# A change to a kernel

A Trainium2 kernel in Tile for eight cores. Each change is traced through the code before it is run; then its result is given, and at the end why.

## The inputs

From the reference program:

~~~python
kernel_name = 'mk_decoder_preln_d1_seqx_r4_8493af'
~~~

The reference program's inputs, by name, type and shape, before any split over the cores:

~~~text
x: bfloat16 [4, 512, 512]
ctx_1024: bfloat16 [4, 512, 256]
L0_attn_w_q: bfloat16 [512, 512]
L0_attn_w_k: bfloat16 [512, 512]
L0_attn_w_v: bfloat16 [512, 512]
L0_attn_w_o: bfloat16 [512, 512]
L0_xattn_in_proj_w: bfloat16 [512, 256]
L0_xattn_conv_w: bfloat16 [512, 4]
L0_xattn_conv_b: bfloat16 [512]
L0_xattn_x_proj_w: bfloat16 [48, 512]
L0_xattn_dt_proj_w: bfloat16 [512, 16]
L0_xattn_dt_proj_b: bfloat16 [512]
L0_xattn_A_log: bfloat16 [512, 16]
L0_xattn_D: bfloat16 [512]
L0_ffn_router_w: bfloat16 [8, 512]
L0_ffn_w_gate: bfloat16 [8, 352, 512]
L0_ffn_w_up: bfloat16 [8, 352, 512]
L0_ffn_w_down: bfloat16 [8, 512, 352]
~~~

## The kernel

This version passes the check below. Parts that the changes do not touch are left out, as marked.

~~~python
import numpy as np
import ml_dtypes
import concourse.bass as bass
from concourse import mybir
from concourse.libnrt import PhysicalAddress, get_dma_mask_from_physical, logical_to_physical_core_id
F32 = mybir.dt.float32
BF = mybir.dt.bfloat16
ACT = mybir.ActivationFunctionType
OP = mybir.AluOpType
AX = mybir.AxisListType
MAGIC = 12582912.0
NEG = -1e30
ALL = ("core_a", "core_b", "hbm")
def input_shard_spec():
    b = ("core_a", "core_b")
    return {
        "x": (b, None, None),
        "ctx_1024": (b, None, None),
        "L0_ffn_w_gate": (ALL, None, None),
        "L0_ffn_w_up": (ALL, None, None),
        "L0_ffn_w_down": (ALL, None, None),
    }
C_ID, C_M, C_OWN, C_OTH, C_BLK, C_TRI, C_IOT, C_W = 0, 128, 384, 1408, 1664, 1668, 1796, 1924
DENSE = 2
CAP = 64
def _route(arm, rank):
    phys = logical_to_physical_core_id(arm.logical - arm.logical % 8 + rank, arm.node_id_4)
    pa = PhysicalAddress.from_phys(phys)
    return pa.pnc, pa.rid, get_dma_mask_from_physical(arm.pa.phys, phys)
# ... lines 30 to 47 left out
def kernel(tc, ins, outs):
    nc = tc.nc
    V, S, T, G, Q = nc.vector, nc.scalar, nc.tensor, nc.gpsimd, nc.sync
# ... lines 51 to 58 left out
    with contextlib.ExitStack() as st:
        sb = st.enter_context(tc.tile_pool(name="sb", bufs=1))
        wk = st.enter_context(tc.tile_pool(name="wk", bufs=2))
        mm = st.enter_context(tc.tile_pool(name="mm", bufs=3, space=bass.MemoryType.PSUM))
        db = st.enter_context(tc.tile_pool(name="db", bufs=2, space=bass.MemoryType.PSUM))
        ya = st.enter_context(tc.tile_pool(name="ya", bufs=1, space=bass.MemoryType.PSUM))
        def ps(shape=(128, 512), dt=F32):
            return mm.tile(list(shape), dt, name="mmt", tag="mm")
        def fs(shape=(128, 512), dt=F32):
            return db.tile(list(shape), dt, name="pf", tag="db")
        def fy(a, shape=(128, 512), dt=F32):
            return ya.tile(list(shape), dt, name="pfy", tag=f"y{a % 2}")
        cst = sb.tile([128, C_W], BF, name="cst")
        ID = cst[:, C_ID:C_ID + 128]
        MSK = cst[:, C_M:C_M + 256]
        ones_f = sb.tile([128, 128], F32, name="ones_f")
        G.memset(ones_f[:], 1.0)
        def after(a, b, sync=False):
            kind = mybir.DependencyClass.Sync if sync else mybir.DependencyClass.NoSync
            tc.add_manual_dep(a.ins, b.ins.name, mybir.DependencyInfo(kind, mybir.DependencyReason.DATA), reason="order")
        cx = sb.tile([128, 4, 256], BF, name="cx", tag="cxt")
        S.dma_start(out=cx[:], in_=ctx[0].rearrange("(a p) d -> p a d", p=128))
        S.dma_start(out=cst[:, 0:128], in_=table[0, :, 0:128])
        wown = sb.tile([128, 2, 512], BF, name="wown", tag="wown")
# ... lines 83 to 85 left out
        ip = sb.tile([128, 2, 2, 256], BF, name="ip", tag="ipt")
# ... lines 87 to 89 left out
        cw = sb.tile([128, 2, 2, 4], BF, name="cw")
# ... lines 91 to 93 left out
        xs = sb.tile([128, 2, 2, 512], BF, name="xs")
# ... lines 95 to 97 left out
        vec = sb.tile([128, 8], BF, name="vec")
        def vload(col, name, k):
            v = ins[name][:].rearrange("(j k p) -> p j k", j=2, k=2)
            with nc.allow_non_contiguous_dma("small vectors"):
                Q.dma_start(out=vec[:, col:col + 2], in_=v[:, :, bass.ds(k, 1)].rearrange("p j k -> p (j k)"))
# ... lines 103 to 106 left out
        xp = sb.tile([48, 2, 2, 128], BF, name="xp")
# ... lines 108 to 110 left out
        dtw = sb.tile([128, 2, 16], BF, name="dtw")
        Q.dma_start(out=dtw[:], in_=ins["L0_xattn_dt_proj_w"][:, :].rearrange("(j k p) d -> p j k d", j=2, k=2)[:, :, bass.ds(hb_s, 1), :])
        al = sb.tile([128, 2, 16], BF, name="al")
        Q.dma_start(out=al[:], in_=ins["L0_xattn_A_log"][:, :].rearrange("(j k p) d -> p j k d", j=2, k=2)[:, :, bass.ds(hb_s, 1), :])
        Q.dma_start(out=cst[:, 128:C_W], in_=table[bass.ds(hb_s, 1), :, 128:C_W].rearrange("a p w -> p (a w)"))
        wg = sb.tile([128, 3, 512], BF, name="wg", tag="wgt")
        wu = sb.tile([128, 3, 512], BF, name="wu", tag="wut")
# ... lines 118 to 120 left out
        wd = sb.tile([128, 4, 352], BF, name="wd", tag="wdt")
        Q.dma_start(out=wd[:], in_=ins["L0_ffn_w_down"][0].rearrange("(a p) i -> p a i", p=128))
        rw = sb.tile([8, 512], BF, name="rw")
        Q.dma_start(out=rw[:], in_=ins["L0_ffn_router_w"][:, :])
        wab_all = sb.tile([128, 8, 2], F32, name="wab_all")
        wt_all = sb.tile([128, 8, 1024], BF, name="wt_all")
        ex_all = nc.dram_tensor("ex_all", [8, 128, 4352], BF)
        grec = [sb.tile([128, 256], BF, name=f"grec{i}") for i in range(2)]
# ... lines 129 to 132 left out
        wabs = sb.tile([128, 2], F32, name="wabs")
        wsum = sb.tile([128, 4], F32, name="wsum")
        G.memset(wsum[:], 0.0)
        wm = sb.tile([128, 4], F32, name="wm")
        thr = sb.tile([128, 4], F32, name="thr")
        tq = sb.tile([128, 2, 512], BF, name="tq", tag="tqx")
        wT = sb.tile([128, 2, 4, 128], BF, name="wT")
        vecf = sb.tile([128, 8], F32, name="vecf")
        ctxT = sb.tile([128, 2, 512], BF, name="ctxT", tag="cth")
        ipT = sb.tile([128, 2, 4, 128], BF, name="ipT", tag="iph")
        xz = sb.tile([128, 4, 515], BF, name="xz", tag="xz")
        G.memset(xz[:, :, 0:3], 0.0)
        u = sb.tile([128, 4, 512], BF, name="u", tag="ux1")
        xpT = sb.tile([128, 4, 48], BF, name="xpT")
        dtT = sb.tile([16, 2, 128], BF, name="dtT")
        xd = sb.tile([48, 512], BF, name="xd")
        cs = nc.dram_tensor("c_scratch", [16, 512], BF)
        Cb = sb.tile([128, 16, 512], BF, name="Cb", tag="big16")
        Bt = sb.tile([128, 4, 16], BF, name="Bt")
        du = sb.tile([128, 2, 512], BF, name="du", tag="dut")
        duT = sb.tile([128, 4, 2, 128], BF, name="duT")
        A = sb.tile([128, 2, 16], F32, name="A")
        st6 = sb.tile([128, 4, 6], F32, name="st6")
        mv = sb.tile([128, 4, 2], F32, name="mv")
        xc = sb.tile([128, 4, 512], F32, name="xc", tag="f8")
        amax = sb.tile([128, 4], F32, name="amax")
        rstd = sb.tile([128, 4], F32, name="rstd")
        esc = sb.tile([128, 1], F32, name="esc")
        lim = sb.tile([1, 1], F32, name="lim")
        fb = sb.tile([128, 1], F32, name="fb")
        dgD = sb.tile([128, 2, 128], BF, name="dgD")
        dgc = wk.tile([128, 4, 4, 128], BF, name="dgc", tag="pT")
        dgcs = [dgc[:, a, :, :] for a in range(4)]
        def rsqrt(dst, var_ap, n, nm):
            t = sb.tile([128, n], F32, name=nm + "_t")
            e = sb.tile([128, n], F32, name=nm + "_e")
            G.memset(e[:], -0.5)
            V.tensor_scalar(out=t[:], in0=var_ap, scalar1=1e-5, scalar2=None, op0=OP.add)
            G.tensor_tensor(out=dst, in0=t[:], in1=e[:], op=OP.pow)
        def weight_mean():
            for m in range(2):
                pr = slice(64 * m, 64 * m + 64)
                V.tensor_reduce(out=wsum[pr, m:4:2], in_=wab_all[pr].rearrange("p r i -> p i r"), axis=AX.X, op=OP.add)
            pw = ps()
            T.matmul(pw[:, 0:4], lhsT=ones_f[:], rhs=wsum[:], start=True, stop=True)
            V.tensor_copy(vecf[:], vec[:])
            V.tensor_scalar(out=wm[:], in0=pw[:, 0:4], scalar1=1.0 / 262144.0, scalar2=1e-5, op0=OP.mult, op1=OP.max)
            for m in range(2):
                sl = slice(64 * m, 64 * m + 64)
                V.tensor_scalar(out=thr[sl, 0:2], in0=wm[sl, m:4:2], scalar1=0.5, scalar2=None, op0=OP.mult)
            V.tensor_scalar(out=thr[:, 2:4], in0=thr[:, 0:2], scalar1=-1.0, scalar2=None, op0=OP.mult)
        def ternary(i):
            pos = wk.tile([128, 512], BF, name="pos", tag="pos")
            V.tensor_scalar(out=pos[:], in0=wown[:, i, :], scalar1=thr[:, i:i + 1], scalar2=None, op0=OP.is_gt)
            V.scalar_tensor_tensor(out=tq[:, i, :], in0=wown[:, i, :], scalar=thr[:, 2 + i:3 + i], in1=pos[:], op0=OP.is_lt, op1=OP.subtract)
        def ternary_t(i):
            pt = ps((128, 512), BF)
            for eb in range(4):
                T.transpose(pt[:, eb * 128:(eb + 1) * 128], tq[:, i, eb * 128:(eb + 1) * 128], ID)
            return S.copy(out=wT[:, i, :, :].rearrange("p b c -> p (b c)"), in_=pt[:])
        ID_f = sb.tile([128, 128], F32, name="ID_f")
        warm = sb.tile([128, 1], F32, name="warm")
        def table_load(func):
            S.activation(out=warm[:], in_=ones_f[:, 0:1], func=func)
        def proj_in(a):
            p = fs()
            for d in range(2):
                T.matmul(p[:], lhsT=ipT[:, d, a, :], rhs=ctxT[:, d, :], start=d == 0, stop=d == 1)
            S.copy(out=xz[:, a, 3:515], in_=p[:])
        def conv_w(a):
            with tc.high_priority():
                G.tensor_tensor(out=dgcs[a], in0=ID.unsqueeze(1).to_broadcast([128, 4, 128]), in1=cw[:, a // 2, a % 2, :].unsqueeze(2).to_broadcast([128, 4, 128]), op=OP.mult)
        def conv(a):
            p = fy(a)
            for jj in range(4):
                T.matmul(p[:], lhsT=dgcs[a][:, jj, :], rhs=xz[:, a, jj:jj + 512], start=jj == 0, stop=jj == 3)
            cbc = (a // 2) + 2 * (a % 2)
            S.activation(out=u[:, a, :], in_=p[:], func=ACT.Silu, bias=vecf[:, cbc:cbc + 1])
        def ln(s):
            xin = xs[:, s // 2, s % 2, :]
            V.bn_stats(out=st6[:, s, :], in_=xin)
        def ln_mean(s):
            V.bn_aggr(out=mv[:, s, :], in_=st6[:, s, :])
        def ln_center(s):
            V.tensor_scalar(out=xc[:, s, :], in0=xs[:, s // 2, s % 2, :], scalar1=mv[:, s, 0:1], scalar2=None, op0=OP.subtract)
        def ln_peak(s):
            V.tensor_reduce(out=amax[:, s:s + 1], in_=xc[:, s, :], axis=AX.X, op=OP.max, apply_absolute_value=True)
        exT = sb.tile([128, 4352], BF, name="exT", tag="e9")
# ... lines 221 to 224 left out
        rT = sb.tile([128, 4, 8], BF, name="rT")
        def expert_t(lo, hi):
            for c in range(lo, hi):
                pool_, tag = (ya, "av") if c < 2 else (ya, f"y{c % 2}") if c < 4 else (mm, "mm") if c < 7 else (ya, "av") if c % 2 else (mm, "mm")
                if c == 11:
                    p = pool_.tile([128, 4, 8], BF, name="pe", tag=tag)
# ... lines 231 to 233 left out
                elif c < 8:
                    src, dst, hb = (wg, gT, c) if c < 4 else (wu, uT, c - 4)
                    p = pool_.tile([128, 352], BF, name="pe", tag=tag)
# ... lines 237 to 240 left out
                else:
                    ib = c - 8
                    n = 128 if ib < 2 else 96
                    p = pool_.tile([128, 512], BF, name="pe", tag=tag)
# ... lines 245 to 247 left out
        ENG = mybir.EngineType
        with tc.manual_schedule(engines={ENG.DVE, ENG.Activation, ENG.PE}):
# ... lines 250 to 284 left out
            conv(2)
            p = fs((128, 4, 48), BF)
            for a in range(4):
                T.transpose(p[:, a, :], xp[:, a // 2, a % 2, :], ID[0:48, 0:48])
            S.copy(out=xpT[:], in_=p[:])
            p = fs((16, 2, 128), BF)
            for j in range(2):
                T.transpose(p[:, j, :], dtw[:, j, :], ID)
            S.copy(out=dtT[:], in_=p[:])
            expert_t(0, 1)
            conv(3)
# ... lines 296 to 310 left out
            for j in range(2):
                G.tensor_scalar(out=dgD[:, j, :], in0=ID, scalar1=vecf[:, 6 + j:7 + j], scalar2=1.0, op0=OP.mult, op1=OP.mult)
            p = fs((48, 512))
            for a in range(4):
                T.matmul(p[:], lhsT=xpT[:, a, :], rhs=u[:, a, :], start=a == 0, stop=a == 3)
            S.copy(out=xd[:], in_=p[:])
            Q.dma_start(out=cs[:, :], in_=xd[32:48, :])
            cb_dma = []
            for lo, hi in ((0, 3), (3, 16)):
                cb_dma.append(Q.dma_start(out=Cb[:, lo:hi, :].rearrange("p n l -> p (n l)"), in_=cs[lo:hi, :].rearrange("n l -> (n l)").partition_broadcast(128)))
            after(cb_dma[1], wt_last, sync=True)
            expert_t(1, 2)
            pd = [fs() for _ in range(2)]
            for j in range(2):
                T.matmul(pd[j][:], lhsT=dtT[:, j, :], rhs=xd[0:16, :], start=True, stop=True)
            delta = sb.tile([128, 2, 512], F32, name="delta", tag="xz")
# ... lines 327 to 330 left out
            pB = ya.tile([128, 4, 16], F32, name="pB", tag="av")
            for tb in range(4):
                for a in range(4):
                    T.matmul(pB[:, tb, :], lhsT=u[:, a, tb * 128:(tb + 1) * 128], rhs=xpT[:, a, 16:32], start=a == 0, stop=a == 3)
            S.copy(out=Bt[:], in_=pB[:])
            expert_t(2, 7)
            G.tensor_copy(ID_f[:], ID)
            G.tensor_copy(fb[:], MSK[:, 128:129])
        wtv = wt_all[:].rearrange("p r (i e m c) -> p r i e m c", i=2, e=4, m=2)
        def WT(m, eb):
            return wtv[:, :, m // 2, eb, m % 2, :]
        def WQK(m, eb, ob):
            return wqk[:, m, eb, 2 * ob:2 * ob + 2, :].rearrange("p r c -> p (r c)")
        IDb4 = ID.unsqueeze(1).to_broadcast([128, 4, 128])
        negm = sb.tile([128, 2, 16], BF, name="negm")
        qz = sb.tile([128, 4, 2, 4, 128], BF, name="qz", tag="q9")
        G.memset(qz[:].rearrange("p a b c d -> p (a b c d)"), 0.0)
        xqk = sb.tile([128, 4352], BF, name="xqk", tag="x9")
        kT = xqk[:, 2048:4096].rearrange("p (a b) -> p a b", a=4)
        va = sb.tile([128, 4, 16, 33], BF, name="va", tag="vat")
        G.memset(va[:, :, :, 32:33].rearrange("p a b c -> p (a b c)"), 1.0)
        sq = sb.tile([128, 4, 6, 128], BF, name="sq", tag="sq")
        qT = sb.tile([128, 4, 2, 128], BF, name="qT", tag="qon")
        am = sb.tile([128, 4], F32, name="am")
        sc = sb.tile([128, 4], F32, name="sc")
        isx = sb.tile([128, 4], F32, name="isx")
        xq = kT
        xqT = xqk[:, 0:2048].rearrange("p (a b c) -> p a b c", a=4, b=4)
        wqk = sb.tile([128, 2, 4, 8, 64], BF, name="wqk", tag="w9")
        BLK = cst[:, C_BLK:C_BLK + 4]
        nm = sb.tile([128, 2], BF, name="nm")
        bd = sb.tile([1, 2], F32, name="bd")
        flag = sb.tile([1, 1], mybir.dt.int32, name="flag")
        st2 = sb.tile([128, 2, 6], F32, name="st2")
        mv2 = sb.tile([128, 2, 2], F32, name="mv2")
        rs2 = sb.tile([128, 2], F32, name="rs2")
        nb2 = sb.tile([128, 2], F32, name="nb2")
        gx = sb.tile([128, 4, 512], F32, name="gx", tag="f8")
        gate, x2 = gx[:, 0:2, :], gx[:, 2:4, :]
        yps = [ya.tile([128, 512], F32, name=f"y{j}", tag=f"y{j}") for j in range(2)]
        dgBs, dAs, pbs, hs, hcs = {}, {}, {}, {}, {}
        tmp, ont = {}, {}
        def inputs(j):
            V.tensor_tensor(out=du[:, j, :], in0=delta[:, j, :], in1=u[:, 2 * j, :], op=OP.mult)
            p = fs((128, 4, 128), BF)
            for tb in range(4):
                T.transpose(p[:, tb, :], du[:, j, tb * 128:(tb + 1) * 128], ID)
            S.copy(out=duT[:, :, j, :], in_=p[:])
        def decay(k):
            n, j = k // 2, k % 2
            dAs[k] = wk.tile([128, 512], F32, name="dA", tag="dA", bufs=6)
            S.activation(out=dAs[k][:], in_=delta[:, j, :], func=ACT.Exp, scale=A[:, j, n:n + 1])
        def diag_b(n):
            dgBs[n] = wk.tile([128, 4, 128], BF, name="dgB", tag="dgB")
            G.tensor_tensor(out=dgBs[n][:], in0=IDb4, in1=Bt[:, :, n:n + 1].to_broadcast([128, 4, 128]), op=OP.mult)
        def drive(k):
            n, j = k // 2, k % 2
            pbs[k] = db.tile([128, 512], F32, name="pb", tag="db")
            for tb in range(4):
                T.matmul(pbs[k][:, tb * 128:(tb + 1) * 128], lhsT=duT[:, tb, j, :], rhs=dgBs[n][:, tb, :], start=True, stop=True)
        def run(k):
            hs[k] = wk.tile([128, 512], BF, name="h", tag="h", bufs=5)
            V.tensor_tensor_scan(out=hs[k][:], data0=dAs.pop(k)[:], data1=pbs.pop(k)[:], initial=0.0, op0=OP.mult, op1=OP.add)
        ON_V = (0, 2, 4, 6, 7, 8, 9, 14, 20, 26, 30, 31)
        def contract(k):
            hcs[k] = wk.tile([128, 512], BF, name="hc", tag="hc", bufs=4)
            (V if k in ON_V else G).tensor_tensor(out=hcs[k][:], in0=hs.pop(k)[:], in1=Cb[:, k // 2, :], op=OP.mult)
        def accumulate(k):
            T.matmul(yps[k % 2][:], lhsT=ID, rhs=hcs.pop(k)[:], start=False, stop=k // 2 == 15)
        def quant_x(s):
            t = wk.tile([128, 512], F32, name="qt", tag="qt")
            V.tensor_scalar(out=t[:], in0=xc[:, s, :], scalar1=sc[:, s:s + 1], scalar2=MAGIC, op0=OP.mult, op1=OP.add)
            V.tensor_scalar(out=xq[:, s, :], in0=t[:], scalar1=MAGIC, scalar2=isx[:, s:s + 1], op0=OP.subtract, op1=OP.mult)
            p = ps((128, 4, 128), BF)
            for eb in range(4):
                T.transpose(p[:, eb, :], xq[:, s, eb * 128:(eb + 1) * 128], ID)
            S.copy(out=xqT[:, :, s, :], in_=p[:])
        def proj_q(ob):
            p = ps((128, 2, 128))
            for eb in range(4):
                T.matmul(p[:], lhsT=WQK(0, eb, ob), rhs=xqT[:, eb, 0:4:2, :], start=eb == 0, stop=eb == 3)
            S.copy(out=qT[:, ob, :, :], in_=p[:])
            S.activation(out=sq[:, ob, 0:2, :], in_=p[:], func=ACT.Square)
        def spread_q(ob):
            for h in range(4):
                pr = slice(32 * h, 32 * h + 32)
                V.tensor_copy(qz[pr, ob, :, h, :], qT[pr, ob, :, :])
        def proj_k(ob):
            p = ps()
            for eb in range(4):
                T.matmul(p[:], lhsT=WQK(1, eb, ob), rhs=xqT[:, eb, :, :], start=eb == 0, stop=eb == 3)
            S.copy(out=kT[:, ob, :], in_=p[:])
            if ob == 3:
                S.activation(out=sq[:, ob, 2:6, :].rearrange("p a b -> p (a b)"), in_=p[:], func=ACT.Square)
            else:
                G.tensor_tensor(out=sq[:, ob, 2:6, :].rearrange("p a b -> p (a b)"), in0=kT[:, ob, :], in1=kT[:, ob, :], op=OP.mult)
        def proj_v(s):
            p = ps()
            for eb in range(4):
                T.matmul(p[:], lhsT=xqT[:, eb, s, :], rhs=WT(2, eb), start=eb == 0, stop=eb == 3)
            S.copy(out=va[:, s, :, 0:32], in_=p[:].rearrange("p (h d) -> p h d", d=32))
        def norms():
            p = tmp["pn"] = ps((128, 32, 4))
            for ob in range(4):
                for t in range(8):
                    T.matmul(p[:, 16 * (t // 4) + 4 * ob + t % 4, :], lhsT=sq[:, ob, t % 2 if t < 4 else t - 2, :], rhs=BLK, start=True, stop=True)
        def norm_max():
            V.tensor_reduce(out=nm[:], in_=tmp["pn"][:].rearrange("p (g a) b -> p g (a b)", g=2), axis=AX.X, op=OP.max)
        def norm_row():
            p = tmp["pr"] = ps((1, 2, 128))
            for a in range(2):
                T.matmul(p[:, a, :], lhsT=nm[:, a:a + 1], rhs=ID, start=True, stop=True)
        def scales():
            V.scalar_tensor_tensor(out=esc[:], in0=wm[:, 0:1], scalar=float(1.0 / np.sqrt(32.0).astype(np.float32)), in1=wm[:, 1:2], op0=OP.mult, op1=OP.mult)
            V.tensor_tensor(out=lim[:], in0=esc[0:1, :], in1=esc[0:1, :], op=OP.mult)
            V.reciprocal(out=lim[:], in_=lim[:])
            V.tensor_scalar(out=lim[:], in0=lim[:], scalar1=3600.0, scalar2=None, op0=OP.mult)
        def bound():
            V.tensor_reduce(out=bd[:], in_=tmp["pr"][:], axis=AX.X, op=OP.max)
            V.scalar_tensor_tensor(out=flag[:], in0=bd[:, 0:1], scalar=bd[:, 1:2], in1=lim[:], op0=OP.mult, op1=OP.is_ge)
        def maxima():
            rv = nc.values_load(flag[0:1, 0:1], engines=(ENG.PE, ENG.DVE), min_val=0, max_val=1)
            with tc.If(rv > 0):
                for j in range(2):
                    if j == 0:
                        for h2 in range(8):
                            p = ps((128, 2, 256))
                            T.matmul(p[:], lhsT=ID, rhs=MSK.unsqueeze(1).to_broadcast([128, 2, 256]), start=True, stop=False, skip_group_check=True)
                            for q in range(2):
                                h = 2 * h2 + q
                                T.matmul(p[:, q, :], lhsT=qz[:, h // 4, 0, h % 4, :], rhs=kT[:, h // 4, 0:256], start=False, stop=q == 1, skip_group_check=True)
                            V.tensor_reduce(out=negm[:, 0, 2 * h2:2 * h2 + 2], in_=p[:], axis=AX.X, op=OP.max, negate=True)
                    else:
                        for h in range(16):
                            p = ps()
                            T.matmul(p[:], lhsT=qz[:, h // 4, 1, h % 4, :], rhs=kT[:, h // 4, :], start=True, stop=False, skip_group_check=True)
                            T.matmul(p[:, 256:512], lhsT=ID, rhs=MSK, start=False, stop=True, skip_group_check=True)
                            V.tensor_reduce(out=negm[:, 1, h:h + 1], in_=p[:], axis=AX.X, op=OP.max, negate=True)
        def score(j, ob, kb):
            nkb = 2 + 2 * j
            if kb == 0:
                tmp["pT", j, ob] = wk.tile([128, 4, 4, 128], BF, name="pT", tag="pT")
            p = ps((128, 4, 128))
            msk = kb - (nkb - 2)
            T.matmul(p[:], lhsT=kT[:, ob, kb * 128:(kb + 1) * 128], rhs=qz[:, ob, j, :, :], start=True, stop=False, skip_group_check=True)
            if msk == 0:
                T.matmul(p[:], lhsT=MSK[:, 0:128], rhs=IDb4, start=False, stop=False, skip_group_check=True)
            for h4 in range(4):
                T.matmul(p[:, h4, :], lhsT=negm[:, j, 4 * ob + h4:4 * ob + h4 + 1].to_broadcast([128, 128]), rhs=ID, start=False, stop=h4 == 3, skip_group_check=True)
            bias = dict(bias=fb[:]) if msk == 1 else {}
            S.activation(out=tmp["pT", j, ob][:, kb, :, :], in_=p[:], func=ACT.Exp, scale=esc[:], **bias)
        def mix(j, ob):
            nkb = 2 + 2 * j
            half, o2 = ob // 2, ob % 2
            if o2 == 0:
                tmp["av"] = ya.tile([128, 8, 33], F32, name="av", tag="av")
            pT = tmp.pop(("pT", j, ob))
            for h4 in range(4):
                for kb in range(nkb):
                    T.matmul(tmp["av"][:, o2 * 4 + h4, :], lhsT=pT[:, kb, h4, :], rhs=va[:, kb, ob * 4 + h4, :], start=kb == 0, stop=kb == nkb - 1)
            if o2 == 1:
                avs = tmp["avs", j, half] = wk.tile([128, 8, 33], F32, name="avs", tag="avs")
                S.copy(out=avs[:], in_=tmp["av"][:])
        def fin(j, half):
            if half == 0:
                ont[j] = sb.tile([128, 16, 32], F32, name=f"on{j}", tag="qon")
            avs = tmp["avs", j, half]
            rec = wk.tile([128, 8], F32, name="rec", tag="rec")
            V.reciprocal(out=rec[:], in_=avs[:, :, 32])
            V.tensor_tensor(out=ont[j][:, half * 8:half * 8 + 8, :], in0=avs[:, :, 0:32], in1=rec[:].unsqueeze(2).to_broadcast([128, 8, 32]), op=OP.mult)
        def quant(j):
            onf = ont[j][:].rearrange("p h d -> p (h d)")
            oa = tmp["oa", j] = sb.tile([128, 4], F32, name=f"oa{j}")
# ... lines 504 to 509 left out
            t = wk.tile([128, 512], F32, name="qt", tag="qt")
            V.tensor_scalar(out=t[:], in0=onf, scalar1=oa[:, 2:3], scalar2=MAGIC, op0=OP.mult, op1=OP.add)
            ai = tmp["ai", j] = wk.tile([128, 512], BF, name="ai", tag="ai")
            V.tensor_scalar(out=ai[:], in0=t[:], scalar1=MAGIC, scalar2=None, op0=OP.subtract)
        def turn(j):
            p = ps((128, 4, 128), BF)
            for eb in range(4):
                T.transpose(p[:, eb, :], tmp["ai", j][:, eb * 128:(eb + 1) * 128], ID)
            aT = tmp["aT", j] = wk.tile([128, 4, 128], BF, name="aT", tag="aT")
            S.copy(out=aT[:], in_=p[:])
        def project(j):
            p = tmp["po", j] = ps()
            for eb in range(4):
                T.matmul(p[:], lhsT=tmp["aT", j][:, eb, :], rhs=WT(3, eb), start=eb == 0, stop=eb == 3)
        def residual(j):
            if j == 0:
                tmp["x1"] = sb.tile([128, 2, 512], F32, name="x1", tag="ux1")[:]
            x1 = tmp["x1"]
            V.scalar_tensor_tensor(out=x1[:, j, :], in0=tmp["po", j][:], scalar=tmp["oa", j][:, 3:4], in1=xs[:, j, 0, :], op0=OP.mult, op1=OP.add)
            V.bn_stats(out=st2[:, j, :], in_=x1[:, j, :])
            V.bn_aggr(out=mv2[:, j, :], in_=st2[:, j, :])
            rsqrt(rs2[:, j:j + 1], mv2[:, j, 1:2], 1, f"r2{j}")
        def shift(j):
            V.scalar_tensor_tensor(out=nb2[:, j:j + 1], in0=mv2[:, j, 0:1], scalar=-1.0, in1=rs2[:, j:j + 1], op0=OP.mult, op1=OP.mult)
        def gates():
            for j in range(2):
                S.activation(out=gate[:, j, :], in_=tmp["x1"][:, j, :], func=ACT.Silu, scale=rs2[:, j:j + 1], bias=nb2[:, j:j + 1])
        def preload():
            table_load(ACT.Silu)
        gsb2 = sb.tile([128, 2, 2, 256], BF, name="gsb", tag="ipt")
        gsb = [gsb2[:, i, :, :] for i in range(2)]
        gsend2 = sb.tile([128, 2, 2, 128], BF, name="gsend", tag="cxt")
        x3s = sb.tile([128, 2, 512], BF, name="x3", tag="tqx")
        SELP = [cst[:, C_OTH + k * 128:C_OTH + (k + 1) * 128] for k in range(2)]
        SELO = [cst[:, C_OWN + k * 128:C_OWN + (k + 1) * 128] for k in range(2)]
        st3 = sb.tile([128, 2, 6], F32, name="st3")
        mv3 = sb.tile([128, 2, 2], F32, name="mv3")
        rs3 = sb.tile([128, 2], F32, name="rs3")
        hT2 = sb.tile([128, 2, 4, 128], BF, name="hT", tag="cth")
        hTs = [hT2[:, i, :, :] for i in range(2)]
        cbcs = []
        comb = sb.tile([128, 2, 8], BF, name="comb")
        th, lg, srt, ex, ge = (sb.tile([128, 2, 8], F32, name=n) for n in ("th", "lg", "srt", "ex", "ge"))
        mkb = sb.tile([128, 2, 8], BF, name="mkb")
        posm = sb.tile([128, 2, 8], F32, name="posm")
        zz = sb.tile([128, 2, 4], F32, name="zz")
        def fsx(i, shape=(128, 512), dt=F32):
            return fs(shape, dt)
        def gated(i):
            for je in range(2):
                V.tensor_tensor(out=gsb[i][:, je, :], in0=yps[je][:, 256 * i:256 * i + 256], in1=gate[:, je, 256 * i:256 * i + 256], op=OP.mult)
        def carry(i):
            p = tmp["px", i] = fs() if i else ya.tile([128, 512], F32, name="px", tag="av")
            T.matmul(p[:], lhsT=ID_f[:], rhs=tmp["x1"][:, i, :], start=True, stop=False, skip_group_check=True)
        def exchange(i):
            gsend = gsend2[:, i, :, :]
            p = fsx(i, (128, 2, 128))
            for je in range(2):
                for k in range(2):
                    T.matmul(p[:, je, :], lhsT=gsb[i][:, je, k * 128:(k + 1) * 128], rhs=SELP[k], start=k == 0, stop=k == 1)
            S.copy(out=gsend, in_=p[:])
            for arm in tc.SwitchCoreId([ENG.Pool], n=256):
                pnc, rid, mask = _route(arm, (arm.logical % 8) ^ 1)
# ... lines 573 to 578 left out
            for je in range(2):
                for k in range(2):
                    c0 = je * 256 + k * 128
                    T.matmul(p[:, c0:c0 + 128], lhsT=gsb[i][:, je, k * 128:(k + 1) * 128], rhs=SELO[k], start=False, stop=False, skip_group_check=True)
        def receive(i):
            p = tmp["px", i]
            for je in range(2):
                for k in range(2):
                    c0 = je * 256 + k * 128
                    T.matmul(p[:, c0:c0 + 128], lhsT=SELP[k], rhs=grec[i][:, je * 128:(je + 1) * 128], start=False, stop=(je == 1 and k == 1), skip_group_check=True)
        def stats3(i):
            V.bn_stats(out=st3[:, i, :], in_=tmp["px", i][:])
            V.bn_aggr(out=mv3[:, i, :], in_=st3[:, i, :])
            rsqrt(rs3[:, i:i + 1], mv3[:, i, 1:2], 1, f"r3{i}")
        def keep_warm(n):
            p = ps()
            for _ in range(n):
                T.matmul(p[:], lhsT=ID, rhs=Cb[:, 0, :], start=True, stop=True)
        def norm3(i):
            if i == 0:
                tmp["h3"] = sb.tile([128, 2, 512], BF, name="h3", tag="iph")
            V.tensor_scalar(out=tmp["h3"][:, i, :], in0=tmp["px", i][:], scalar1=mv3[:, i, 0:1], scalar2=rs3[:, i:i + 1], op0=OP.subtract, op1=OP.mult)
        def keep_x2(i):
            S.copy(out=x2[:, i, :], in_=tmp["px", i][:])
        def turn3(i):
            h3 = tmp["h3"][:, i, :]
            p = fsx(i, (128, 4, 128), BF)
            for hb in range(4):
                T.transpose(p[:, hb, :], h3[:, hb * 128:(hb + 1) * 128], ID)
            S.copy(out=hTs[i], in_=p[:])
        def logits(i):
            p = tmp["plg", i] = fsx(i, (128, 8))
            for hb in range(4):
                T.matmul(p[:], lhsT=hTs[i][:, hb, :], rhs=rT[:, hb, :], start=hb == 0, stop=hb == 3)
        def route_a(i):
            V.tensor_copy(lg[:, i, :], tmp["plg", i][:])
            V.max(out=srt[:, i, :], in_=lg[:, i, :])
            V.tensor_scalar(out=ex[:, i, :], in0=lg[:, i, :], scalar1=srt[:, i, 0:1], scalar2=None, op0=OP.subtract)
            S.activation(out=th[:, i, :], in_=ex[:, i, :], func=ACT.Tanh, scale=0.5)
            V.tensor_scalar(out=mkb[:, i, :], in0=lg[:, i, :], scalar1=srt[:, i, 1:2], scalar2=None, op0=OP.is_ge)
        def route_b(i):
            V.tensor_scalar(out=ex[:, i, :], in0=th[:, i, :], scalar1=-1.0, scalar2=1.0, op0=OP.mult, op1=OP.add)
            V.reciprocal(out=ex[:, i, :], in_=ex[:, i, :])
            V.scalar_tensor_tensor(out=ex[:, i, :], in0=th[:, i, :], scalar=1.0, in1=ex[:, i, :], op0=OP.add, op1=OP.mult)
            V.tensor_tensor(out=ge[:, i, :], in0=mkb[:, i, :], in1=ex[:, i, :], op=OP.mult)
            V.tensor_reduce(out=zz[:, i, 0:1], in_=ex[:, i, :], axis=AX.X, op=OP.add)
            V.tensor_reduce(out=zz[:, i, 1:2], in_=ge[:, i, :], axis=AX.X, op=OP.add)
            V.scalar_tensor_tensor(out=zz[:, i, 2:3], in0=zz[:, i, 0:1], scalar=1e-20, in1=zz[:, i, 1:2], op0=OP.mult, op1=OP.add)
            V.reciprocal(out=zz[:, i, 3:4], in_=zz[:, i, 2:3])
            V.tensor_scalar(out=comb[:, i, :], in0=ge[:, i, :], scalar1=zz[:, i, 3:4], scalar2=None, op0=OP.mult)
        def route_c(i):
            if i == 0:
                cbc = sb.tile([128, 2, DENSE, 128], BF, name="cbc", tag="vat")
                cbcs.extend(cbc[:, j, :, :] for j in range(2))
            p = fsx(i, (128, DENSE, 128))
            for e in range(DENSE):
                T.matmul(p[:, e, :], lhsT=comb[:, i, e:e + 1].to_broadcast([128, 128]), rhs=ID, start=True, stop=True)
            S.copy(out=cbcs[i], in_=p[:])
        NS = 8 - DENSE
        TRI = cst[:, C_TRI:C_TRI + 128]
        full = sb.tile([1, 1], mybir.dt.int32, name="full")
        most = sb.tile([1, 1], F32, name="most")
        def count(i):
            p = tmp["pc", i] = ya.tile([128, 8], F32, name="pc", tag="av")
            T.matmul(p[:], lhsT=TRI, rhs=mkb[:, i, :], start=True, stop=True)
        def place(i, rnd=0):
            if i == 0:
                tmp["pl", rnd] = sb.tile([128, NS, 2, CAP], BF, name=f"pl{rnd}", tag="wdt")
            if rnd == 0:
                V.tensor_tensor(out=posm[:, i, :], in0=tmp["pc", i][:], in1=mkb[:, i, :], op=OP.mult)
            V.tensor_tensor(out=tmp["pl", rnd][:, :, i, :], in0=posm[:, i, DENSE:8].unsqueeze(2).to_broadcast([128, NS, CAP]),
                            in1=cst[:, C_IOT + CAP * rnd:C_IOT + CAP * rnd + CAP].unsqueeze(1).to_broadcast([128, NS, CAP]), op=OP.is_equal)
        def crowded():
            p = ya.tile([1, 16], F32, name="pf", tag="av")
            T.matmul(p[:], lhsT=TRI[:, 127:128], rhs=mkb[:].rearrange("p a b -> p (a b)"), start=True, stop=True)
            V.tensor_reduce(out=most[:], in_=p[:], axis=AX.X, op=OP.max)
            V.tensor_scalar(out=full[:], in0=most[:], scalar1=CAP + 0.5, scalar2=None, op0=OP.is_gt)
        def place_w(i, rnd=0):
            if i == 0:
                tmp["pw", rnd] = sb.tile([128, NS, 2, CAP], BF, name=f"pw{rnd}", tag="wut")
            V.tensor_tensor(out=tmp["pw", rnd][:, :, i, :], in0=tmp["pl", rnd][:, :, i, :], in1=comb[:, i, DENSE:8].unsqueeze(2).to_broadcast([128, NS, CAP]), op=OP.mult)
        def place_z(rnd=0):
            t = tmp["pt", rnd] = sb.tile([128, NS, 2, 128], BF, name=f"pt{rnd}", tag="ux1" if rnd else "wgt")
            for i in range(2):
                (V if rnd else G).memset(t[CAP * (1 - i):CAP * (1 - i) + CAP, :, i, :], 0.0)
        def place_t(rnd=0):
            t = tmp["pt", rnd]
            for lo in range(0, NS, 4):
                n = min(4, NS - lo)
                p = fs((128, n, 128), BF)
                for q in range(n):
                    T.transpose(p[:, q, :], tmp["pw", rnd][:, lo + q, :, :].rearrange("p i s -> p (i s)"), ID)
                for i in range(2):
                    pr = slice(CAP * i, CAP * i + CAP)
                    S.copy(out=t[pr, lo:lo + n, i, :], in_=p[pr])
        exw, accs, a2s = {}, {}, {}
        ring, turns = {}, {"sg": 0, "a1": 3, "a2": 6}
        def slot(tag, n):
            if not ring:
                ring[0] = sb.tile([128, 8, 3, 128], BF, name="moe", tag="sq")
            c = ring[tag] = ring.get(tag, -1) + 1
            return ring[0][:, turns[tag] + c % n, :, :]
        def load(e):
            exw[e] = sb.tile([128, 4352], BF, name=f"exw{e}", tag=("exa", "exb", "exc", "w9", "e9", "q9", "x9", "big16")[e])[:]
            Q.dma_start(out=exw[e], in_=ex_all[e, :, :])
        def gate_up(i, e, xin=None):
            xin = hTs[i] if xin is None else xin
            pgu = [ps((128, 3, 128)) for _ in range(2)]
            for w in range(2):
                for ib in range(3):
                    for hb in range(4):
                        c0 = w * 1408 + hb * 352 + ib * 128
                        T.matmul(pgu[w][:, ib, :], lhsT=exw[e][:, c0:c0 + 128], rhs=xin[:, hb, :], start=hb == 0, stop=hb == 3)
            sg = slot("sg", 3)
            S.activation(out=sg, in_=pgu[0][:], func=ACT.Silu)
            a2s[i, e] = pgu[1], sg
        def mul(i, e, a1=None):
            pu, sg = a2s.pop((i, e))
            a1 = a2s[i, e] = slot("a1", 3) if a1 is None else a1
            V.tensor_tensor(out=a1, in0=pu[:], in1=sg, op=OP.mult)
        def weigh(i, e):
            a1 = a2s.pop((i, e))
            if i and "keep" not in tmp:
                tmp["keep"] = sb.tile([128, 2, 3, 128], BF, name="a2k", tag="dut")
            a2 = a2s[i, e] = tmp["keep"][:, e, :, :] if i else slot("a2", 2)
            V.tensor_tensor(out=a2, in0=a1, in1=cbcs[i][:, e:e + 1, :].to_broadcast([128, 3, 128]), op=OP.mult)
        def down(i, e, first=False):
            if first and i == 0:
                accs.update((ch, ya.tile([128, 512], F32, name=f"acc{ch}", tag=f"y{ch}")) for ch in range(2))
            a2 = a2s.pop((i, e)) if i == 0 else a2s[i, e]
            for ch in range(2 - i):
                for ib in range(3):
                    n = 128 if ib < 2 else 96
                    c0 = 2816 + 512 * ib + 256 * ch
                    T.matmul(accs[ch][:, 256 * i:256 * i + 256], lhsT=a2[0:n, ib, :], rhs=exw[e][0:n, c0:c0 + 256], start=first and i == 0 and ib == 0, stop=False, skip_group_check=True)
        def gather(e):
            p = fs((128, 4, 2, CAP))
            for hb in range(4):
                for i in range(2):
                    T.matmul(p[:, hb, i, :], lhsT=tmp["h3"][:, i, hb * 128:(hb + 1) * 128], rhs=tmp["pl", 0][:, e - DENSE, i, :], start=True, stop=True)
            xg = tmp["xg", e] = wk.tile([128, 4, 128], BF, name="xg", tag="hc", bufs=4)
            S.copy(out=xg[:].rearrange("p a b -> p (a b)"), in_=p[:].rearrange("p a i s -> p (a i s)"))
        def gate_up_g(e):
            gate_up(2, e, tmp.pop(("xg", e)))
        def mul_g(e):
            if e == DENSE:
                tmp["a1x"] = [sb.tile([128, 5, 3, 128], BF, name="a1x", tag="xz"), sb.tile([128, 2, 3, 128], BF, name="a1y", tag="wown")]
            c = e - DENSE
            mul(2, e, tmp["a1x"][c // 5][:, c % 5, :, :])
        def down_g(e, ch):
            a1 = a2s[2, e]
            p = ya.tile([128, 256], F32, name="py", tag="av") if ch == 0 or e % 2 else fs((128, 256))
            for ib in range(3):
                n = 128 if ib < 2 else 96
                c0 = 2816 + 512 * ib + 256 * ch
                T.matmul(p[:], lhsT=a1[0:n, ib, :], rhs=exw[e][0:n, c0:c0 + 256], start=ib == 0, stop=ib == 2)
            yg = tmp["yg", e, ch] = wk.tile([128, 256], BF, name="yg", tag="hc", bufs=4) if ch and e == 7 else wk.tile([128, 256], BF, name="yg", tag="h", bufs=5)
            if ch and e % 2:
                V.tensor_copy(yg[:], p[:])
            else:
                S.copy(out=yg[:], in_=p[:])
        def scatter(e, ch, last=False):
            yg = tmp["yg", e, ch]
            for i in range(2 - ch):
                T.matmul(accs[ch][:, 256 * i:256 * i + 256], lhsT=tmp["pt", 0][:, e - DENSE, i, :], rhs=yg[:], start=False, stop=last and i == 1 - ch, skip_group_check=True)
        def quarter():
            p = accs[2] = ps((128, 256))
            for e in range(DENSE):
                for ib in range(3):
                    n = 128 if ib < 2 else 96
                    c0 = 2816 + 512 * ib + 256
                    T.matmul(p[:], lhsT=a2s[1, e][0:n, ib, :], rhs=exw[e][0:n, c0:c0 + 256], start=e == 0 and ib == 0, stop=False)
        def scatter_q(e, last=False):
            T.matmul(accs[2][:], lhsT=tmp["pt", 0][:, e - DENSE, 1, :], rhs=tmp["yg", e, 1][:], start=False, stop=last)
        def overflow():
            with tc.If(tmp["rv"] > 0):
                for i in range(2):
                    place(i, 1)
                for i in range(2):
                    place_w(i, 1)
                place_z(1)
                place_t(1)
                xg = [wk.tile([128, 4, 2, CAP], BF, name="xg2", tag="dA", bufs=6) for _ in range(NS)]
                for hb in range(4):
                    for i in range(2):
                        p = fs((128, NS, CAP))
                        T.matmul(p[:], lhsT=tmp["h3"][:, i, hb * 128:(hb + 1) * 128], rhs=tmp["pl", 1][:, :, i, :], start=True, stop=True)
                        for c in range(NS):
                            (S.copy if c % 2 else V.tensor_copy)(out=xg[c][:, hb, i, :], in_=p[:, c, :])
                for e in range(DENSE, 8):
                    x = xg[e - DENSE]
                    pgu = [ps((128, 352)) for _ in range(2)]
                    for w in range(2):
                        for hb in range(4):
                            c0 = w * 1408 + hb * 352
                            T.matmul(pgu[w][:], lhsT=x[:, hb, :, :].rearrange("p i s -> p (i s)"), rhs=exw[e][:, c0:c0 + 352], start=hb == 0, stop=hb == 3)
                    sg = slot("sg", 3).rearrange("p a b -> p (a b)")[:, 0:352]
                    S.activation(out=sg, in_=pgu[0][:], func=ACT.Silu)
                    a1 = slot("a1", 3).rearrange("p a b -> p (a b)")[:, 0:352]
                    V.tensor_tensor(out=a1, in0=pgu[1][:], in1=sg, op=OP.mult)
                    p = fs((128, 3, 128), BF)
                    for ib in range(3):
                        n = 128 if ib < 2 else 96
                        T.transpose(p[0:n, ib, :], a1[:, ib * 128:ib * 128 + n], ID)
                    aT = slot("a2", 2)
                    S.copy(out=aT[:, 0:2, :], in_=p[:, 0:2, :])
                    S.copy(out=aT[0:96, 2, :], in_=p[0:96, 2, :])
                    p = ya.tile([128, 512], F32, name="py", tag="av")
                    for ib in range(3):
                        n = 128 if ib < 2 else 96
                        T.matmul(p[:], lhsT=aT[0:n, ib, :], rhs=exw[e][0:n, 2816 + 512 * ib:3328 + 512 * ib], start=ib == 0, stop=ib == 2)
                    yg = wk.tile([128, 512], BF, name="yg2", tag="h", bufs=5)
                    S.copy(out=yg[:], in_=p[:])
                    p = fs((128, 256))
                    T.matmul(p[:], lhsT=tmp["pt", 1][:, e - DENSE, 1, :], rhs=yg[:, 256:512], start=True, stop=True)
                    V.tensor_tensor(out=x2[:, 1, 256:512], in0=p[:], in1=x2[:, 1, 256:512], op=OP.add)
                    for i in range(2):
                        for ch in range(2 - i):
                            T.matmul(accs[ch][:, 256 * i:256 * i + 256], lhsT=tmp["pt", 1][:, e - DENSE, i, :], rhs=yg[:, 256 * ch:256 * ch + 256], start=False, stop=False, skip_group_check=True)
        def read_full():
            tmp["rv"] = nc.values_load(full[0:1, 0:1], engines=(ENG.PE, ENG.DVE, ENG.Activation), min_val=0, max_val=1)
        PARTS = ((range(2), 0, 0, 512), (range(1), 256, 512, 256), (range(1, 2), 256, 768, 256))
        def total(c):
            halves, col, lo, n = PARTS[c]
            x3 = x3s[:].rearrange("p a b -> p (a b)")[:, lo:lo + n]
            xin = x2[:, halves[0]:halves[-1] + 1, col:col + 256]
            V.tensor_tensor(out=x3.rearrange("p (i h) -> p i h", h=256), in0=accs[c][:, 0:n].rearrange("p (i h) -> p i h", h=256), in1=xin, op=OP.add)
            tmp["x3", c] = x3, wt_all[:].rearrange("p r c -> p (r c)")[:, 8 * lo:8 * (lo + n)].rearrange("p (r h) -> p r h", r=8)
        def deliver(*parts):
            if parts[0] == 0:
                tmp["c2"] = st.enter_context(tc.collective(replica_groups=groups, shared_outs=[wt_all[:]], sems=3))
# ... lines 810 to 828 left out
        def send_experts():
            inc = cc.remote_dma_broadcast_einops(ex_all[:, :, :], exT[:], remote_sem=sem_e, repeat="R p f -> S R p f")
            cc.wait_inc(sem_e, inc, acquire=[ex_all[:, :, :]])
        slots = {
            0: ([], [(proj_q, 0), (proj_k, 0)]),
            1: ([(spread_q, 0)], [(proj_q, 1)]),
            2: ([], [(proj_k, 1)]),
            3: ([(spread_q, 1)], [(proj_q, 2)]),
            4: ([], [(proj_k, 2), (expert_t, 7, 9)]),
# ... lines 838 to 857 left out
            25: ([], []),
            26: ([(fin, 1, 1), (quant, 1)], [(drive, 28), (turn, 1)]),
            27: ([], [(drive, 29), (project, 1)]),
            28: ([], []),
            29: ([(residual, 1)], []),
            30: ([(shift, 1)], [(preload,), (gates,)]),
            31: ([], [(carry, 0)]),
        }
        def end_exchange():
            cst_st.close()
        late = [
            (gated, 0), (exchange, 0), (gated, 1), (exchange, 1), (end_exchange,), (receive, 0), (stats3, 0), (receive, 1), (stats3, 1), (keep_warm, 6), (norm3, 0), (turn3, 0), (keep_x2, 0),
            (keep_warm, 2), (logits, 0), (gate_up, 0, 0), (place_z,), (route_a, 0), (norm3, 1), (turn3, 1), (route_b, 0),
            (gate_up, 0, 1), (count, 0), (logits, 1), (route_c, 0), (mul, 0, 0), (route_a, 1), (keep_x2, 1), (gate_up, 1, 0),
            (place, 0), (count, 1), (mul, 0, 1), (weigh, 0, 0), (down, 0, 0, True), (place, 1), (gate_up, 1, 1), (mul, 1, 0), (weigh, 0, 1),
            (crowded,), (down, 0, 1), (gather, 2), (route_b, 1), (read_full,), (gather, 3), (mul, 1, 1), (route_c, 1), (gate_up_g, 2),
            (weigh, 1, 0), (weigh, 1, 1), (down, 1, 0), (down, 1, 1), (place_w, 0), (place_w, 1), (mul_g, 2),
        ]
        for e in range(DENSE, 8):
            if e + 2 < 8:
                late.append((gather, e + 2))
            if e + 1 < 8:
                late.append((gate_up_g, e + 1))
            if e == DENSE:
                late.append((place_t,))
            if e == 7:
                late += [(scatter, 6, 0), (overflow,)]
            late.append((down_g, e, 0))
            if e + 1 < 8:
                late.append((mul_g, e + 1))
            if DENSE < e < 7:
                late.append((scatter, e - 1, 0))
        late += [(down_g, DENSE, 1), (scatter, 7, 0, True), (total, 0), (deliver, 0)]
        for e in range(DENSE, 8):
            if e + 1 < 8:
                late.append((down_g, e + 1, 1))
            else:
                late += [(quarter,)] + [(scatter_q, d) for d in range(DENSE, 7)]
            late.append((scatter, e, 1, e == 7))
        late += [(total, 1), (scatter_q, 7, True), (total, 2), (deliver, 1, 2)]
        with tc.manual_schedule(engines={ENG.DVE, ENG.Activation, ENG.PE, ENG.SP, ENG.Pool}):
            V.tensor_tensor(out=am[:], in0=amax[:], in1=rstd[:], op=OP.mult)
            V.tensor_scalar(out=am[:], in0=am[:], scalar1=1e-5, scalar2=None, op0=OP.max)
            V.tensor_scalar(out=isx[:], in0=am[:], scalar1=1.0 / 127.0, scalar2=None, op0=OP.mult)
            V.reciprocal(out=sc[:], in_=isx[:])
            V.tensor_tensor(out=sc[:], in0=sc[:], in1=rstd[:], op=OP.mult)
            for j in range(2):
                T.matmul(yps[j][:], lhsT=dgD[:, j, :], rhs=u[:, 2 * j, :], start=True, stop=False)
            quant_x(0)
            inputs(0)
            diag_b(0)
            inputs(1)
# ... lines 910 to 922 left out
            for k in range(32):
                on_vector, meanwhile = slots[k]
                if k % 2 == 0 and k + 4 < 32:
                    diag_b(k // 2 + 2)
                run(k)
                if k > 0:
                    contract(k - 1)
                while ahead[0] < min(32, k + 3 if k < 8 else 12 if k == 8 else 15 if k < 11 else k + 5):
                    decay(ahead[0])
                    ahead[0] += 1
                for step in on_vector + meanwhile:
                    if step[0] is drive and k > 2:
                        accumulate(k - 3)
                    step[0](*step[1:])
                if k + 2 < 32 and k + 2 not in pbs:
                    if k > 2:
                        accumulate(k - 3)
# ... lines 940 to 947 left out
            for k in range(29, 32):
                accumulate(k)
            for step in late:
                step[0](*step[1:])
~~~

## The check

Each version is built for the chip and then run in the instruction-level simulator with its race detector on. The run must end, and the outputs must be finite and agree with the reference within bounds. A version can fail by a data race, a semaphore race, a deadlock, NaN or inf, wrong values, a read of memory that it has not written, or a refusal by the build. The simulator fills memory that was never written with NaN and refuses most reads of bytes that still belong to an earlier tile. Tile gives a tile its slot at its first write; tiles of one tag take their slots in the order in which the code first writes them, while other ready work may be reordered; a deadlock over slots is found when the kernel is built.

## Change 1, to the kernel above

~~~diff
--- before.py
+++ after.py
@@ -657,6 +657,20 @@
             if i == 0:
                 tmp["pw", rnd] = sb.tile([128, NS, 2, CAP], BF, name=f"pw{rnd}", tag="wut")
             V.tensor_tensor(out=tmp["pw", rnd][:, :, i, :], in0=tmp["pl", rnd][:, :, i, :], in1=comb[:, i, DENSE:8].unsqueeze(2).to_broadcast([128, NS, CAP]), op=OP.mult)
+        def pair_w(i):
+            if i == 0:
+                tmp["pw", 0] = sb.tile([128, NS // 2, 2, 2, CAP], BF, name="pw0", tag="wut")
+            V.tensor_tensor(out=tmp["pw", 0][:, :, i, :, :], in0=tmp["pl", 0][:, :, i, :].rearrange("p (a e) s -> p a e s", e=2),
+                            in1=comb[:, i, DENSE:8].rearrange("p (a e) -> p a e", e=2).unsqueeze(3).to_broadcast([128, NS // 2, 2, CAP]), op=OP.mult)
+        def pair_t():
+            t = tmp["pt", 0] = sb.tile([128, NS // 2, 2, 128], BF, name="pt0", tag="wgt")
+            for lo in range(0, NS // 2, 2):
+                n = min(2, NS // 2 - lo)
+                p = fs((128, n, 2, 128), BF)
+                for q in range(n):
+                    for i in range(2):
+                        T.transpose(p[:, q, i, :], tmp["pw", 0][:, lo + q, i, :, :].rearrange("p e s -> p (e s)"), ID)
+                S.copy(out=t[:, lo:lo + n, :, :], in_=p[:])
         def place_z(rnd=0):
             t = tmp["pt", rnd] = sb.tile([128, NS, 2, 128], BF, name=f"pt{rnd}", tag="ux1" if rnd else "wgt")
             for i in range(2):
@@ -732,15 +746,16 @@
                 n = 128 if ib < 2 else 96
                 c0 = 2816 + 512 * ib + 256 * ch
                 T.matmul(p[:], lhsT=a1[0:n, ib, :], rhs=exw[e][0:n, c0:c0 + 256], start=ib == 0, stop=ib == 2)
-            yg = tmp["yg", e, ch] = wk.tile([128, 256], BF, name="yg", tag="hc", bufs=4) if ch and e == 7 else wk.tile([128, 256], BF, name="yg", tag="h", bufs=5)
-            if ch and e % 2:
-                V.tensor_copy(yg[:], p[:])
-            else:
-                S.copy(out=yg[:], in_=p[:])
-        def scatter(e, ch, last=False):
-            yg = tmp["yg", e, ch]
+            c = (e - DENSE) // 2
+            half = slice(CAP * (e % 2), CAP * (e % 2) + CAP)
+            if e % 2 == 0:
+                tmp["yg", c, ch] = wk.tile([128, 2, 256], BF, name="yg", tag="h", bufs=5)
+            yg = tmp["yg", c, ch]
+            S.copy(out=yg[half, 0, :], in_=p[0:CAP])
+            V.tensor_copy(yg[half, 1, :], p[CAP:2 * CAP])
+        def scatter(c, ch, last=False):
             for i in range(2 - ch):
-                T.matmul(accs[ch][:, 256 * i:256 * i + 256], lhsT=tmp["pt", 0][:, e - DENSE, i, :], rhs=yg[:], start=False, stop=last and i == 1 - ch, skip_group_check=True)
+                T.matmul(accs[ch][:, 256 * i:256 * i + 256], lhsT=tmp["pt", 0][:, c, i, :], rhs=tmp["yg", c, ch][:, i, :], start=False, stop=last and i == 1 - ch, skip_group_check=True)
         def quarter():
             p = accs[2] = ps((128, 256))
             for e in range(DENSE):
@@ -748,8 +763,8 @@
                     n = 128 if ib < 2 else 96
                     c0 = 2816 + 512 * ib + 256
                     T.matmul(p[:], lhsT=a2s[1, e][0:n, ib, :], rhs=exw[e][0:n, c0:c0 + 256], start=e == 0 and ib == 0, stop=False)
-        def scatter_q(e, last=False):
-            T.matmul(accs[2][:], lhsT=tmp["pt", 0][:, e - DENSE, 1, :], rhs=tmp["yg", e, 1][:], start=False, stop=last)
+        def scatter_q(c, last=False):
+            T.matmul(accs[2][:], lhsT=tmp["pt", 0][:, c, 1, :], rhs=tmp["yg", c, 1][:, 1, :], start=False, stop=last)
         def overflow():
             with tc.If(tmp["rv"] > 0):
                 for i in range(2):
@@ -867,11 +882,11 @@
             cst_st.close()
         late = [
             (gated, 0), (exchange, 0), (gated, 1), (exchange, 1), (end_exchange,), (receive, 0), (stats3, 0), (receive, 1), (stats3, 1), (keep_warm, 6), (norm3, 0), (turn3, 0), (keep_x2, 0),
-            (keep_warm, 2), (logits, 0), (gate_up, 0, 0), (place_z,), (route_a, 0), (norm3, 1), (turn3, 1), (route_b, 0),
+            (keep_warm, 2), (logits, 0), (gate_up, 0, 0), (route_a, 0), (norm3, 1), (turn3, 1), (route_b, 0),
             (gate_up, 0, 1), (count, 0), (logits, 1), (route_c, 0), (mul, 0, 0), (route_a, 1), (keep_x2, 1), (gate_up, 1, 0),
             (place, 0), (count, 1), (mul, 0, 1), (weigh, 0, 0), (down, 0, 0, True), (place, 1), (gate_up, 1, 1), (mul, 1, 0), (weigh, 0, 1),
             (crowded,), (down, 0, 1), (gather, 2), (route_b, 1), (read_full,), (gather, 3), (mul, 1, 1), (route_c, 1), (gate_up_g, 2),
-            (weigh, 1, 0), (weigh, 1, 1), (down, 1, 0), (down, 1, 1), (place_w, 0), (place_w, 1), (mul_g, 2),
+            (weigh, 1, 0), (weigh, 1, 1), (down, 1, 0), (down, 1, 1), (pair_w, 0), (pair_w, 1), (mul_g, 2),
         ]
         for e in range(DENSE, 8):
             if e + 2 < 8:
@@ -879,22 +894,20 @@
             if e + 1 < 8:
                 late.append((gate_up_g, e + 1))
             if e == DENSE:
-                late.append((place_t,))
-            if e == 7:
-                late += [(scatter, 6, 0), (overflow,)]
+                late.append((pair_t,))
+            if e == 6:
+                late += [(mul_g, 7), (scatter, 1, 0), (overflow,)]
             late.append((down_g, e, 0))
-            if e + 1 < 8:
+            if e < 6:
                 late.append((mul_g, e + 1))
-            if DENSE < e < 7:
-                late.append((scatter, e - 1, 0))
-        late += [(down_g, DENSE, 1), (scatter, 7, 0, True), (total, 0), (deliver, 0)]
-        for e in range(DENSE, 8):
-            if e + 1 < 8:
-                late.append((down_g, e + 1, 1))
-            else:
-                late += [(quarter,)] + [(scatter_q, d) for d in range(DENSE, 7)]
-            late.append((scatter, e, 1, e == 7))
-        late += [(total, 1), (scatter_q, 7, True), (total, 2), (deliver, 1, 2)]
+            if e == DENSE + 2:
+                late.append((scatter, 0, 0))
+        late += [(down_g, DENSE, 1), (scatter, 2, 0, True), (total, 0), (deliver, 0)]
+        for e in range(DENSE + 1, 8):
+            late.append((down_g, e, 1))
+            if e % 2 == 0:
+                late.append((scatter, (e - DENSE) // 2 - 1, 1))
+        late += [(quarter,), (scatter_q, 0), (scatter_q, 1), (scatter, 2, 1, True), (total, 1), (scatter_q, 2, True), (total, 2), (deliver, 1, 2)]
         with tc.manual_schedule(engines={ENG.DVE, ENG.Activation, ENG.PE, ENG.SP, ENG.Pool}):
             V.tensor_tensor(out=am[:], in0=amax[:], in1=rstd[:], op=OP.mult)
             V.tensor_scalar(out=am[:], in0=am[:], scalar1=1e-5, scalar2=None, op0=OP.max)
~~~

### Trace

1. Hunks in order.
 - `pair_w`: new, DVE. Writes `pw0` as [128,3,2,2,64] BF, tag "wut", reading `pl0` and `comb`.
 - `pair_t`: new, PE transposes into an `fs` tile (tag "db"). An ACT copy then writes `pt0` as [128,3,2,128] BF, tag "wgt".
 - `down_g`: `yg` becomes one [128,2,256] BF tile per expert pair and `ch`, tag "h". It is filled by one ACT and one DVE copy per expert; the "hc" variant is gone.
 - `scatter` and `scatter_q`: indexed by pair c = 0..2, K = 128 rows of (expert, slot).
 - `late`: `place_z` for round 0 is dropped, `pair_w` and `pair_t` are substituted, and `overflow` and `mul_g(7)` move to trip e = 6. The scatter order is new.

2. `pair_w` shapes. `pl0[:, :, i, :]` is [128,6,64] and becomes [128,3,2,64]. `comb[:, i, 2:8]` is [128,6], becomes [128,3,2], then is broadcast over 64. The output `[:, :, i, :, :]` is [128,3,2,64], with a-step 256, e-step 64 and s-step 1. Is this too many dims for a DVE two-tensor op? The Trainium skill's page on DVE operands gives that layout three 3-D patterns, and the SBUF page counts partitions separately as active channels. Three free dims fit, and e and s (or a and e) also merge. Both SBUF inputs start at partition 0. Who writes the inputs? `place(0)` and `place(1)` fill both i of `pl0`; `route_b(0)` and `route_b(1)` fill `comb`. All four precede `(pair_w, 0)` in `late`.

3. `pair_t`. First trip: lo=0, n=2, `p` is [128,2,2,128] BF = 1024 B, within one 2 KiB bank. Last trip: lo=2, n=1, 512 B. Each transpose reads `pw0[:, lo+q, i]` as 128 contiguous columns (e s) and writes BF, the input dtype. Each innermost run is 128 elements, starting at multiples of 256 B, so the transposed pairs of 2-byte elements fill aligned words. The output row is e*64+s and its column is the token. The copy covers pairs 0..1, then 2, all 128 partitions and both i.

4. Does dropping `place_z` leave `pt0` with unwritten bytes? The old layout needed zeros in the half of the rows belonging to the other i. The new one separates i in the free dim, and all 3×2×128 columns on 128 rows are copied. Nothing remains for the memset to cover. `overflow` still calls `place_z(1)` before `place_t(1)`, with its own `pt1` and `pw1` keys in the old layout. `pw1` takes "wut" after `pair_t`, the last reader of `pw0`.

5. `down_g` rows. `gather` writes columns i*64+s, so the rows of `p` are (i,s): rows 0:64 are i=0 and rows 64:128 are i=1. For e=2: half is 0:64; ACT writes `yg[0:64,0]` from `p[0:64]`, DVE writes `yg[0:64,1]` from `p[64:128]`. For e=3: half is 64:128; ACT moves rows 0:64 to 64:128, and DVE stays on 64:128. Are the shifted copies legal? Starts are 0 or 64 with 64 rows, and each operand has its own start address. The Trainium skill's DVE hold model treats input and output start quadrants independently. A change of quadrant makes the instruction held; the hang condition needs two SBUF inputs, and here the one input is in PSUM. Input and output counts are both 64×256.

6. Do ACT and DVE collide on the bank of `p`? ACT reads partitions 0..63 and DVE 64..127, different quadrants of one bank; the PSUM page measures that case clean. Tile also orders same-bank pairs within a tensor. The next writer of the bank is a new tile of tag "av" or "db", released after both readers.

7. Is all of `yg` written before the matmul reads it? Each expert writes one half of the rows for both i; the even one allocates the tile.
 - e=2: `down_g(2,0)` allocates (0,0).
 - e=3: `down_g(3,0)` completes it.
 - e=4: `down_g(4,0)` allocates (1,0), then `scatter(0,0)`.
 - e=5: `down_g(5,0)` completes (1,0).
 - e=6: `gate_up_g(7)`, `mul_g(7)`, `scatter(1,0)`, `overflow`, `down_g(6,0)` allocating (2,0).
 - e=7: `down_g(7,0)`.
 - Then `down_g(2,1)` and `scatter(2,0,True)`.
 For ch 1: e=4 gives `scatter(0,1)` after experts 2 and 3, e=6 gives `scatter(1,1)` after 4 and 5, and the tail gives `scatter(2,1)` after 7. `scatter_q` 0, 1, 2 follow `quarter`, which creates `accs[2]`.

8. Slots of tag "h": 5 of 1024 B, and 2×256×2 = 1024 B fits. Before `overflow`, (0,0) and (1,0) have both been read by earlier scatters, so the six `yg2` tiles can rotate. Afterwards (2,0), (0,1), (1,1) and (2,1) are at most four live tiles. No fifth wait forms a cycle.

9. Does moving `overflow` to e=6 starve it or read early? `gather(7)` is at e=5, so `pl0` has no later reader and `pl1` may take "wdt". `gate_up_g(7)` holds two of three "mm" slots and the overflow asks for two; `(mul_g, 7)` before it frees them. `mul_g(6)` comes from e=5 under `if e < 6`, so every `mul_g` occurs once. The a1 results for 6 and 7 live in `a1x` index 4 and `a1y` index 0, not in the ring that overflow reuses. "av" is free because the copies of `down_g(5,0)` precede it.

10. Values. The sum over 128 rows (e,s) of `pt0[row,c,i,t] * yg[row,i,:]` is the two experts' contributions for i, with the same BF roundings and a different fp32 order. `scatter(c,0)` does i=0 and 1, `scatter(c,1)` does i=0, and `scatter_q` does i=1, matching the old coverage. All use `start=False` onto banks opened by `down(0,0,True)` or `quarter`. The stops land on the last scatter of each accumulator, before its `total`.

11. `deliver` is partly left out, but its calls keep their order after `total(0)` and `total(2)`; nothing is claimed about its body. No added semaphore or DMA appears.

12. Every suspicion closes. The riskiest new access is the scatter's full 128-row read of `yg`, closed by `half = slice(CAP * (e % 2), CAP * (e % 2) + CAP)` with both copies, and by each pair's scatter following its odd expert. The partition-shifted copies are the remaining legality doubt. The forecast is a pass.

Verdict before the run: it passes the check (chance of passing: 88 in 100).

### Result

The version passed the check.

## Why change 1 passed

A near version deadlocked:

~~~text
concourse.bass_interp.DeadlockException: Deadlock detected!
Tile yg2_2812 (needed by I-2698, BassTileConditionalBlock from kernel.py::769) is waiting for a slot of tag 'h' of pool 'wk' (bufs=5); only 1 of that tag's slots is held (by yg_2692), but this control-flow block can't start until as many are free as its body uses.
If the tiles on a line above must be live at the same time, raise bufs= for their tag or give some of them another tag.
Core 0, ins I-2971, InstMatmult from kernel.py::748 deadlocked waiting for instruction I-2959, InstMatmult from kernel.py::804 to start in instruction I-2971
[cut]
~~~

From that version to this one:

~~~diff
--- before.py
+++ after.py
@@ -896,8 +896,8 @@
             if e == DENSE:
                 late.append((pair_t,))
-            if e == 7:
-                late += [(scatter, 1, 0), (overflow,)]
+            if e == 6:
+                late += [(mul_g, 7), (scatter, 1, 0), (overflow,)]
             late.append((down_g, e, 0))
-            if e + 1 < 8:
+            if e < 6:
                 late.append((mul_g, e + 1))
             if e == DENSE + 2:
~~~

The easiest place to break was slot supply for `overflow()`. Its body first-writes six `yg2` tiles on tag "h" with `bufs=5`, so by the rule in the message the conditional block cannot start until all five slots are free.

In the near version, trip e = 6 held `(down_g, 6, 0)`, ahead of the block, which allocates the pair tile (2,0). Trip e = 7 then ran `(scatter, 1, 0), (overflow,)`, and only afterwards `(down_g, 7, 0)` and `scatter(2,0,True)`. So `yg` was held by a reader queued behind the block: "only 1 of that tag's slots is held (by yg_2692)". The message gives no pair index, but the order of `late` does: (0,0) and (1,0) have their only readers before the block, so the held tile is (2,0).

Here `if e == 6:` puts `(mul_g, 7), (scatter, 1, 0), (overflow,)` ahead of `(down_g, 6, 0)`. Pairs (0,0) and (1,0) have been read by `scatter(0,0)` and `scatter(1,0)`, and (2,0) is not yet allocated, so no "h" slot is held.

Moving the block earlier leaves `gate_up_g(7)`'s second "mm" tile waiting for its `mul_g`; `(mul_g, 7)` ahead of `overflow` frees it, and `if e < 6:` keeps it from running twice. The unpaired kernel was safe at e = 7 because `(scatter, 6, 0)` drained its tile first.

On a chip. No chip run of this version is shown, and a pass in the simulator leaves that open.

The trace in hindsight. The forecast was right. Step 8 decided it: (0,0) and (1,0) are read before `overflow`, so "the six `yg2` tiles can rotate". It did not state the rule that the block needs all five free at once, which the message supplies; the fact it used satisfies that rule.

Step 9 is false in "the overflow asks for two": six experts take two `pgu` tiles each, 12 on three "mm" slots, so the block needs all three free. Its "frees them" is also too wide: the first `pgu` tile is freed by the Silu inside `gate_up_g(7)`, and only the second waits for `(mul_g, 7)`. Its conclusion stands, since `(mul_g, 7)` precedes the block. Step 1 is false in saying that `mul_g(7)` moves to trip e = 6: the old loop already issued it there, after `(down_g, 6, 0)`, and the change only puts it ahead of `overflow` in that trip. Step 12's choice of riskiest access missed this place; the near version failed on tag "h" slots, not on the 128-row read of `yg`. The pass settles for the checker the partition-shifted copies that step 12 left as a doubt. Step 11 rightly claimed nothing about `deliver`.

To carry over. When tiles are merged so that one stays live across more steps, check every conditional block queued between its first write and its last reader: if the block's body uses all slots of that tag, a single slot held by a tile that the body does not use blocks it.
